# A change to a kernel

A Trainium2 kernel in Tile for eight cores. Each change is traced through the code before it is run; then its result is given, and at the end why.

## The inputs

From the reference program:

~~~python
kernel_name = 'mk_metaformer_d2_conv_nchw128_f904db'
~~~

The reference program's inputs, by name, type and shape, before any split over the cores:

~~~text
x: bfloat16 [32, 128, 32, 32]
L0_conv_gamma: bfloat16 [128]
L0_conv_beta: bfloat16 [128]
L0_conv_w_in: bfloat16 [256, 128]
L0_conv_b_in: bfloat16 [256]
L0_conv_w_ih: bfloat16 [512, 256]
L0_conv_b_ih: bfloat16 [512]
L0_conv_w_hh: bfloat16 [512, 512]
L0_conv_b_hh: bfloat16 [512]
L0_conv_w_out: bfloat16 [128, 512]
L0_conv_b_out: bfloat16 [128]
L0_ffn_router_w: bfloat16 [128, 8]
L0_ffn_router_b: bfloat16 [8]
L0_ffn_expert_w: bfloat16 [8, 128, 128]
L0_ffn_expert_b: bfloat16 [8, 128]
L1_conv_kernel: bfloat16 [128, 9, 1, 128]
L1_conv_bias: bfloat16 [128]
L1_ffn_W: bfloat16 [128, 128]
L1_ffn_V: bfloat16 [128, 128]
L1_ffn_gamma: bfloat16 [128]
L1_ffn_beta: bfloat16 [128]
~~~

## The kernel

This version passes the check below. Lines that stand in the diff are not repeated here, as marked.

~~~python
from contextlib import ExitStack
import concourse.bass as bass
from concourse import mybir
from concourse.masks import make_identity
F32, F16, BF = mybir.dt.float32, mybir.dt.float16, mybir.dt.bfloat16
I32 = mybir.dt.int32
AF = mybir.ActivationFunctionType
ALU = mybir.AluOpType
AX = mybir.AxisListType
# ... lines 10 to 15 stand in the diff
    return {"x": (("core_a", "core_b", "hbm"), None, None, None)}
def kernel(tc, ins, outs):
    nc = tc.nc
    mm, act, dve, pool = nc.tensor.matmul, nc.scalar.activation, nc.vector, nc.gpsimd
# ... lines 20 to 80 stand in the diff
            pl = ps()
            plv = pl[:, 0:64].rearrange("p (j e) -> p j e", j=4)
# ... lines 83 to 113 stand in the diff
        win = kp.tile([128, 256], F32, name="win")
        wv1 = kp.tile([128, 2, 128], BF, name="wv1")
        for k in range(4):
            p = ps()
            for m in range(4):
                mm(p[:, m * 128:(m + 1) * 128], lhsT=wbig[:, m, k * 128:(k + 1) * 128], rhs=idb[:], start=True, stop=True)
            nc.any.tensor_copy(whh[:, k, :], p[:])
        for k in range(2):
            p = ps()
            for m in range(4):
                mm(p[:, m * 128:(m + 1) * 128], lhsT=wih_r[:, m, k * 128:(k + 1) * 128], rhs=idb[:], start=True, stop=True)
            nc.any.tensor_copy(wih[:, k, :], p[:])
        p = ps()
        for k in range(4):
            mm(p[:, k * 128:(k + 1) * 128], lhsT=wout_r[:, k * 128:(k + 1) * 128], rhs=idb[:], start=True, stop=True)
        nc.any.tensor_copy(wou[:].rearrange("p a b -> p (a b)"), p[:])
        p = ps()
        for m in range(2):
            mm(p[:, m * 128:(m + 1) * 128], lhsT=win_r[:, m, :], rhs=idb[:], start=True, stop=True)
        mm(p[:, 256:384], lhsT=w1r[:], rhs=idb[:], start=True, stop=True)
        mm(p[:, 384:512], lhsT=v1r[:], rhs=idb[:], start=True, stop=True)
        nc.any.tensor_copy(win[:], p[:, 0:256])
        nc.any.tensor_copy(wv1[:].rearrange("p a b -> p (a b)"), p[:, 256:512])
        w1T, v1T = wv1[:, 0, :], wv1[:, 1, :]
        sm = kp.tile([128, 16], F32, name="sm")
        dve.tensor_copy(sm[:], smb[:])
        bg = kp.tile([128, 4], F32, name="bg")
        dve.tensor_tensor(out=bg[:], in0=sm[:, 4:8], in1=sm[:, 8:12], op=ALU.add)
        ncb = kp.tile([128, 1], F32, name="ncb")
        dve.tensor_scalar(out=ncb[:], in0=sm[:, 13:14], scalar1=-1.0, scalar2=None, op0=ALU.mult)
        prb = ps()
        mm(prb[:, 0:8], lhsT=one[0:1, :], rhs=rb1[:], start=True, stop=True)
        dve.tensor_tensor(out=rbp[:], in0=rbp[:], in1=prb[:, None, 0:8].broadcast_to([128, 4, 8]), op=ALU.add)
        flg = kp.tile([1, 2], I32, name="flg")
        pvv = ps()
        mm(pvv[:, 0:128], lhsT=v1r[:], rhs=v1r[:], start=True, stop=True)
        vab = wk.tile([128, 128], F32, name="vab")
        vrs = kp.tile([128, 1], F32, name="vrs")
        act(vab[:], pvv[:, 0:128], AF.Abs, accum_out=vrs[:])
        vgt = kp.tile([128, 1], BF, name="vgt")
        dve.tensor_scalar(out=vgt[:], in0=vrs[:], scalar1=1.21, scalar2=None, op0=ALU.is_gt)
        pvf = ps()
        mm(pvf[0:1, 0:1], lhsT=vgt[:], rhs=one[:, 0:1], start=True, stop=True)
        dve.tensor_copy(flg[:, 1:2], pvf[0:1, 0:1])
        def allreduce(part, tag):
            every = kp.tile([128, 8, 2], F32, name="every" + tag)
            tot = kp.tile([128, 2], F32, name="tot" + tag)
            with tc.collective(replica_groups=GROUPS, shared_outs=[every[:]], sems=1) as cc:
                (recv,) = cc.sems
                inc = cc.remote_dma_broadcast_einops(every[:], part[:], remote_sem=recv, repeat="R p f -> S p R f")
                cc.wait_inc(recv, inc, acquire=[every[:]])
            dve.tensor_reduce(out=tot[:], in_=every[:].rearrange("p r f -> p f r"), axis=AX.X, op=ALU.add)
            return tot
        def bn_affine(tot, g, b, tag):
            mv = kp.tile([128, 6], F32, name="mv" + tag)
            dve.tensor_tensor(out=mv[:, 2:3], in0=tot[:, 0:1], in1=tot[:, 0:1], op=ALU.mult)
            dve.tensor_tensor(out=mv[:, 2:3], in0=tot[:, 1:2], in1=mv[:, 2:3], op=ALU.subtract)
            dve.tensor_scalar(out=mv[:, 2:3], in0=mv[:, 2:3], scalar1=0.0, scalar2=1e-5, op0=ALU.max, op1=ALU.add)
            pool.tensor_tensor(out=mv[:, 3:4], in0=mv[:, 2:3], in1=nh[:, 0:1], op=ALU.pow)
            dve.tensor_tensor(out=mv[:, 3:4], in0=mv[:, 3:4], in1=g, op=ALU.mult)
            dve.tensor_tensor(out=mv[:, 4:5], in0=tot[:, 0:1], in1=mv[:, 3:4], op=ALU.mult)
            dve.tensor_tensor(out=mv[:, 5:6], in0=b, in1=mv[:, 4:5], op=ALU.subtract)
            return mv[:, 3:4], mv[:, 5:6]
        part0 = kp.tile([128, 2], F32, name="part0")
        mv2 = kp.tile([128, 2], F32, name="mv2")
        dve.bn_aggr(mv2[:], bst[:].rearrange("p j s -> p (j s)"))
        dve.tensor_scalar(out=part0[:, 0:1], in0=mv2[:, 0:1], scalar1=0.125, scalar2=None, op0=ALU.mult)
        dve.scalar_tensor_tensor(out=part0[:, 1:2], in0=mv2[:, 0:1], scalar=mv2[:, 0:1], in1=mv2[:, 1:2], op0=ALU.mult, op1=ALU.add)
        dve.tensor_scalar(out=part0[:, 1:2], in0=part0[:, 1:2], scalar1=0.125, scalar2=None, op0=ALU.mult)
        tot0 = allreduce(part0, "0")
        a0, c0 = bn_affine(tot0, sm[:, 0:1], sm[:, 1:2], "0")
        wz = kp.tile([128, 256], F16, name="wz")
        dve.tensor_scalar(out=wz[:], in0=win[:], scalar1=a0, scalar2=None, op0=ALU.mult)
        pb = ps()
        for m in range(2):
# ... lines 189 to 227 stand in the diff
                mm(acc[m // 2][:, m % 2, :], lhsT=whh[:, k, m * 128:(m + 1) * 128], rhs=hin[k // 2][:, k % 2, :],
                   start=False, stop=last, skip_group_check=True)
            for k in range(2):
                for m in range(4):
                    w(k, m)
            for s in range(2):
                for k in (2, 3):
# ... lines 235 to 327 stand in the diff
        mm(pf[0:1, 0:1], lhsT=vb[:], rhs=one[:, 0:1], start=True, stop=True)
# ... lines 329 to 357 stand in the diff
            xc, plv = center(xv)
            pr_ = spread(rstd(plv, 1e-5, F16))
            dve.tensor_tensor(out=xl[:], in0=pr_[:], in1=xc[:], op=ALU.mult)
            pq = ps()
            mm(pq[:], lhsT=w1T, rhs=xl[:], start=True, stop=True)
            dst = wxp[:, 8:8 + 4096].rearrange("c (i t) -> c i t", i=4)[:, :, b * 128:(b + 1) * 128]
            act(dst, pq[:].rearrange("c (i t) -> c i t", i=4), AF.Copy, accum_out=w12[:, 0, b:b + 1])
# ... lines 365 to 371 stand in the diff
                    pcv = pr.tile([128, 2, 32], F32, name="accA" if g == 0 else "accB")
                    for k in range(9):
# ... lines 374 to 383 stand in the diff
        dve.tensor_reduce(out=part1[:], in_=w12[:], axis=AX.X, op=ALU.add)
        dve.tensor_scalar(out=part1[:], in0=part1[:], scalar1=1.0 / 32768, scalar2=None, op0=ALU.mult)
        tot1 = allreduce(part1, "1")
        a1, c1 = bn_affine(tot1, sm[:, 14:15], sm[:, 15:16], "1")
        for b in range(8):
            v = wxp[:, 8 + b * 512:8 + (b + 1) * 512]
            if b % 2:
                act(v, v, AF.Identity, bias=c1, scale=a1)
# ... lines 392 to 399 stand in the diff
            if yin is None:
                act(yout, src, AF.Sigmoid)
                return
            pa = pr.tile([128, 256], F32, name="accA" if g == 0 else "accB")
            mm(pa[:], lhsT=idh[:], rhs=src, start=True, stop=False)
            mm(pa[:], lhsT=v1T, rhs=yin, start=False, stop=True)
            act(yout, pa[:], AF.Sigmoid)
        def vout(g, p):
            sl = slice(2048 * g + p, 2048 * (g + 1), 8)
            dve.tensor_tensor(out=outb[:].rearrange("c i t -> c (i t)")[:, sl], in0=x2[:].rearrange("c i t -> c (i t)")[:, sl],
                              in1=ym[g][:, p, :], op=ALU.add)
        yin = [None, None]
        for p_ in range(8):
            for g in range(2):
                vstep(g, p_, True, yin[g], yw[g][p_ % 2][:])
                yin[g] = yw[g][p_ % 2][:]
        for g in range(2):
            dve.memset(yin[g].rearrange("p (i k) -> p i k", k=128)[:, :, 0:1], 0.0)
        for p_ in range(8):
            for g in range(2):
                vstep(g, p_, False, yin[g], ym[g][:, p_, :])
                yin[g] = ym[g][:, p_, :]
                vout(g, p_)
        redo1 = nc.values_load(flg[:, 1:2], min_val=0, max_val=128)
        with tc.If(redo1 > 0):
            with tc.For_i(0, 127, 1):
                cur = [None, None]
                for g in range(2):
                    y0 = yw[g][0]
                    dve.tensor_copy(y0[:, 1:256], ym[g][:, 7, 0:255])
                    dve.memset(y0[:].rearrange("p (i k) -> p i k", k=128)[:, :, 0:1], 0.0)
                    cur[g] = y0[:]
                for p_ in range(8):
                    for g in range(2):
                        vstep(g, p_, False, cur[g], ym[g][:, p_, :])
                        cur[g] = ym[g][:, p_, :]
            for p_ in range(8):
                for g in range(2):
                    vout(g, p_)
        with tc.tile_pool(name="rv", bufs=2) as rv:
            for i in range(4):
                every = rv.tile([128, 8, 1024], BF, name="rcv")
                with tc.collective(replica_groups=GROUPS, shared_outs=[every[:]], sems=1) as cc:
                    (recv,) = cc.sems
                    inc = cc.remote_dma_broadcast_einops(every[:], outb[:, i, :], remote_sem=recv, repeat="R p f -> S p R f")
# ... lines 445 to 447 stand in the diff
~~~

## The check

Each version is built for the chip and then run in the instruction-level simulator with its race detector on. The run must end, and the outputs must be finite and agree with the reference within bounds. A version can fail by a data race, a semaphore race, a deadlock, NaN or inf, wrong values, a read of memory that it has not written, or a refusal by the build. The simulator fills memory that was never written with NaN and refuses most reads of bytes that still belong to an earlier tile. Tile gives a tile its slot at its first write; tiles of one tag take their slots in the order in which the code first writes them, while other ready work may be reordered; a deadlock over slots is found when the kernel is built. The race detector takes semaphore waits and drains, with what follows from them, as order. Queue order serves between TensorE's matmuls and transposes, except in the row-tile case below; on another engine it does not order a compute instruction's write after an earlier compute instruction's read, whatever the distance. It also counts as data races, when nothing orders them, two engines on one PSUM bank and 32-partition quadrant, reads included; two matmuls from different row tiles of one tiling mode into one bank and quadrant; and two Pool instructions in which different Q7 cores both read or both write the same 16 partitions, the cores being counted from each operand's start partition. A wait on an engine's compute instruction covers its earlier compute instructions. Most reads of SBUF or PSUM bytes last written under another tensor's name are refused, padding included.

## Change 1, to the kernel above

~~~diff
--- before.py
+++ after.py
@@ -10,6 +10,7 @@
 PSUM = bass.MemoryType.PSUM
 GROUPS = [list(range(8))]
 WARM = 28
+L, NC_ = 64, 64
 TOL = 2.0 ** -7
 SM = dict(gamma=0, beta=1, b_in=2, b_ih=4, b_hh=8, b_out=12, cb=13, g1=14, b1=15)
 def input_shard_spec():
@@ -20,61 +21,67 @@
     out = outs[0]
     with tc.tile_pool(name="keep", bufs=1) as kp, tc.tile_pool(name="wk", bufs=2) as wk, \
             tc.tile_pool(name="pr", bufs=2, space=PSUM) as pr, tc.tile_pool(name="pw", bufs=4, space=PSUM) as pw:
+        late = ExitStack()
         rnn_scope = ExitStack()
         rn = rnn_scope.enter_context(tc.tile_pool(name="rnn", bufs=1))
+        dr = rnn_scope.enter_context(tc.tile_pool(name="dr", bufs=3, space=bass.MemoryType.DRAM))
+        pre_scope = ExitStack()
+        pre = pre_scope.enter_context(tc.tile_pool(name="pre", bufs=1))
         def ps():
             return pw.tile([128, 512], F32, name="w")
         x_sb = kp.tile([128, 4096], BF, name="x_sb")
         for i in range(4):
             nc.sync.dma_start(out=x_sb[:, i * 1024:(i + 1) * 1024], in_=ins["x"][i].rearrange("c h w -> c (h w)"))
+        idf = kp.tile([128, 128], F32, name="idf")
+        make_identity(nc, idf[:])
         smb = kp.tile([128, 16], BF, name="smb")
-        for key, name, n in (("gamma", "L0_conv_gamma", 1), ("beta", "L0_conv_beta", 1), ("b_in", "L0_conv_b_in", 2),
-                             ("b_ih", "L0_conv_b_ih", 4), ("b_hh", "L0_conv_b_hh", 4), ("b_out", "L0_conv_b_out", 1),
-                             ("cb", "L1_conv_bias", 1), ("g1", "L1_ffn_gamma", 1), ("b1", "L1_ffn_beta", 1)):
-            nc.gpsimd.dma_start(out=smb[:, SM[key]:SM[key] + n], in_=ins[name].rearrange("(j p) -> p j", p=128))
-        wbig = rn.tile([128, 4, 512], BF, name="wbig")
+        for n_, (key, name, n) in enumerate((
+                ("gamma", "L0_conv_gamma", 1), ("beta", "L0_conv_beta", 1), ("b_in", "L0_conv_b_in", 2),
+                ("b_ih", "L0_conv_b_ih", 4), ("b_hh", "L0_conv_b_hh", 4), ("b_out", "L0_conv_b_out", 1),
+                ("cb", "L1_conv_bias", 1), ("g1", "L1_ffn_gamma", 1), ("b1", "L1_ffn_beta", 1))):
+            pool.dma_start(out=smb[:, SM[key]:SM[key] + n], in_=ins[name].rearrange("(j p) -> p j", p=128))
+        wbig = pre.tile([128, 4, 512], BF, name="wbig")
         nc.scalar.dma_start(out=wbig[:], in_=ins["L0_conv_w_hh"].rearrange("(m p) k -> p m k", p=128))
-        win_r = rn.tile([128, 2, 128], BF, name="win_r")
+        win_r = pre.tile([128, 2, 128], BF, name="win_r")
         nc.scalar.dma_start(out=win_r[:], in_=ins["L0_conv_w_in"].rearrange("(m p) k -> p m k", p=128))
-        wih_r = rn.tile([128, 4, 256], BF, name="wih_r")
+        wih_r = pre.tile([128, 4, 256], BF, name="wih_r")
         nc.scalar.dma_start(out=wih_r[:], in_=ins["L0_conv_w_ih"].rearrange("(m p) k -> p m k", p=128))
-        wout_r = rn.tile([128, 512], BF, name="wout_r")
+        wout_r = pre.tile([128, 512], BF, name="wout_r")
         nc.scalar.dma_start(out=wout_r[:], in_=ins["L0_conv_w_out"][:, :])
         rw = kp.tile([128, 8], BF, name="rw")
-        nc.gpsimd.dma_start(out=rw[:], in_=ins["L0_ffn_router_w"][:, :])
+        nc.sync.dma_start(out=rw[:], in_=ins["L0_ffn_router_w"][:, :])
         rb1 = kp.tile([1, 8], BF, name="rb1")
-        nc.gpsimd.dma_start(out=rb1[:], in_=ins["L0_ffn_router_b"].rearrange("(o e) -> o e", o=1))
+        nc.sync.dma_start(out=rb1[:], in_=ins["L0_ffn_router_b"].rearrange("(o e) -> o e", o=1))
         ew = kp.tile([128, 8, 128], BF, name="ew")
         nc.sync.dma_start(out=ew[:], in_=ins["L0_ffn_expert_w"].rearrange("e d c -> d e c"))
-        eb = kp.tile([8, 128], BF, name="eb")
-        nc.gpsimd.dma_start(out=eb[:], in_=ins["L0_ffn_expert_b"][:, :])
+        eb = kp.tile([128, 128], BF, name="eb")
+        dve.memset(eb[:], 0.0)
+        nc.sync.dma_start(out=eb[8:16, :], in_=ins["L0_ffn_expert_b"][:, :])
         ck = kp.tile([128, 9, 128], BF, name="ck")
         nc.sync.dma_start(out=ck[:], in_=ins["L1_conv_kernel"].rearrange("c k o d -> c (k o) d"))
         w1r = kp.tile([128, 128], BF, name="w1r")
         nc.sync.dma_start(out=w1r[:], in_=ins["L1_ffn_W"][:, :])
         v1r = kp.tile([128, 128], BF, name="v1r")
         nc.sync.dma_start(out=v1r[:], in_=ins["L1_ffn_V"][:, :])
-        idf = kp.tile([128, 128], F32, name="idf")
-        make_identity(nc, idf[:])
         idb = kp.tile([128, 128], BF, name="idb")
         idh = kp.tile([128, 128], F16, name="idh")
         dve.tensor_copy(idb[:], idf[:])
         dve.tensor_copy(idh[:], idf[:])
         cen = kp.tile([128, 128], BF, name="cen")
         dve.tensor_scalar(out=cen[:], in0=idf[:], scalar1=1.0 / 128, scalar2=None, op0=ALU.subtract)
-        avg = kp.tile([128, 128], BF, name="avg")
-        pool.memset(avg[:], 1.0 / 128)
+        avg = kp.tile([128, 1], BF, name="avg")
+        dve.memset(avg[:], 1.0 / 128)
         one = kp.tile([128, 128], BF, name="one")
-        pool.memset(one[:], 1.0)
+        dve.memset(one[:], 1.0)
         rbp = kp.tile([128, 4, 8], F32, name="rbp")
         for e in range(8):
-            pool.memset(rbp[:, :, e:e + 1], -1e-6 * e)
-        nh = kp.tile([128, 4], F32, name="nh")
-        pool.memset(nh[:], -0.5)
+            dve.memset(rbp[:, :, e:e + 1], -1e-6 * e)
+        nh = kp.tile([128, 32], F32, name="nh")
+        dve.memset(nh[:], -0.5)
         def center(xs, stat_rhs=None):
             pc = ps()
             mm(pc[:], lhsT=cen[:], rhs=xs, start=True, stop=True)
-            xc = wk.tile([128, 512], F16, name="xc")
+            xc = wk.tile([128, 512], F16, name="xc", bufs=4)
             act(xc[:], pc[:], AF.Copy)
             sq = wk.tile([128, 512], BF, name="sq")
             act(sq[:], pc[:], AF.Square)
@@ -83,31 +90,53 @@
             for j in range(4):
                 if stat_rhs is not None:
                     mm(plv[:, j, 0:8], lhsT=xc[:, j * 128:(j + 1) * 128], rhs=stat_rhs, start=True, stop=True)
-                mm(plv[:, j, 8:9], lhsT=sq[:, j * 128:(j + 1) * 128], rhs=avg[:, 0:1], start=True, stop=True)
+                mm(plv[:, j, 8:9], lhsT=sq[:, j * 128:(j + 1) * 128], rhs=avg[:], start=True, stop=True)
             return xc, plv
         def rstd(plv, eps, dt):
             v = wk.tile([128, 4], F32, name="v4")
             dve.tensor_scalar(out=v[:], in0=plv[:, :, 8], scalar1=eps, scalar2=None, op0=ALU.add)
             r = wk.tile([128, 4], dt, name="r4" + ("h" if dt == F16 else "f"))
-            pool.tensor_tensor(out=r[:], in0=v[:], in1=nh[:], op=ALU.pow)
+            pool.tensor_tensor(out=r[:], in0=v[:], in1=nh[:, 0:4], op=ALU.pow)
             return r
         def spread(r):
             pr_ = ps()
             for j in range(4):
                 mm(pr_[:, j * 128:(j + 1) * 128], lhsT=r[:, j:j + 1].broadcast_to([128, 128]), rhs=idh[:], start=True, stop=True)
             return pr_
-        xg = rn.tile([128, 32, 4, 130], F16, name="xg")
-        pool.memset(xg[:, :, :, 0:2], 0.0)
-        ln0 = rn.tile([128, 32, 128], F16, name="ln0")
+        xg = rn.tile([128, 64, 4, 66], F16, name="xg")
+        dve.memset(xg[:, :, :, 0:2], 0.0)
+        gt = [kp.tile([128, 512], F16, name=f"gt{i}") for i in range(2)]
+        for i in range(2):
+            dve.memset(gt[i][:], 0.0)
+        ln0 = rn.tile([128, 64, 64], F16, name="ln0")
         bst = kp.tile([128, 8, 6], F32, name="bst")
+        xc0 = pre.tile([128, 8, 512], F16, name="xc0")
+        sq0 = pre.tile([128, 8, 512], BF, name="sq0")
+        v0 = kp.tile([128, 32], F32, name="v0")
+        r0 = kp.tile([128, 32], F16, name="r0")
+        pl0 = [pr.tile([128, 16], F32, name="accA"), pr.tile([128, 16], F32, name="accB")]
         for j in range(8):
-            xc, plv = center(x_sb[:, j * 512:(j + 1) * 512])
-            pr_ = spread(rstd(plv, 1e-6, F16))
-            dst = ln0[:, :, 16 * j:16 * (j + 1)].rearrange("c p k -> c k p")
-            dve.tensor_tensor(out=dst, in0=pr_[:].rearrange("c (k p) -> c k p", p=32),
-                              in1=xc[:].rearrange("c (k p) -> c k p", p=32), op=ALU.mult)
+            pc = ps()
+            mm(pc[:], lhsT=cen[:], rhs=x_sb[:, j * 512:(j + 1) * 512], start=True, stop=True)
+            if j % 2:
+                act(xc0[:, j], pc[:], AF.Copy)
+            else:
+                dve.tensor_copy(xc0[:, j], pc[:])
+            act(sq0[:, j], pc[:], AF.Square)
+            for i in range(4):
+                c = 4 * (j % 4) + i
+                mm(pl0[j // 4][:, c:c + 1], lhsT=sq0[:, j, i * 128:(i + 1) * 128], rhs=avg[:], start=True, stop=True)
+            if j % 4 == 3:
+                sl = slice(16 * (j // 4), 16 * (j // 4) + 16)
+                dve.tensor_scalar(out=v0[:, sl], in0=pl0[j // 4][:], scalar1=1e-6, scalar2=None, op0=ALU.add)
+                pool.tensor_tensor(out=r0[:, sl], in0=v0[:, sl], in1=nh[:, 0:16], op=ALU.pow)
         for j in range(8):
-            dve.bn_stats(bst[:, j, :], ln0[:, 4 * j:4 * j + 4, :].rearrange("c p k -> c (p k)"))
+            pr_ = spread(r0[:, 4 * j:4 * j + 4])
+            dve.tensor_tensor(out=ln0[:, :, 8 * j:8 * (j + 1)].rearrange("c p k -> c k p"),
+                              in0=pr_[:].rearrange("c (k p) -> c k p", p=64),
+                              in1=xc0[:, j].rearrange("c (k p) -> c k p", p=64), op=ALU.mult)
+        for j in range(8):
+            dve.bn_stats(bst[:, j, :], ln0[:, 8 * j:8 * j + 8, :].rearrange("c p k -> c (p k)"))
         whh = kp.tile([128, 4, 512], BF, name="whh")
         wih = kp.tile([128, 2, 512], BF, name="wih")
         wou = kp.tile([128, 4, 128], BF, name="wou")
@@ -189,39 +218,43 @@
             mm(pb[:, m:m + 1], lhsT=win[:, m * 128:(m + 1) * 128], rhs=c0, start=True, stop=True)
         bz = kp.tile([128, 2], F32, name="bz")
         dve.tensor_tensor(out=bz[:], in0=pb[:, 0:2], in1=sm[:, 2:4], op=ALU.add)
-        HA = rn.tile([128, 32, 2, 128], F16, name="HA")
-        HB = rn.tile([128, 32, 2, 128], F16, name="HB")
-        t2 = kp.tile([128, 32, 128], F16, name="t2")
-        lnb = kp.tile([128, 32, 128], F16, name="lnb")
-        hwA = [kp.tile([128, 2, 128], F16, name=f"hwA{i}") for i in range(2)]
-        hwB = [kp.tile([128, 2, 128], F16, name=f"hwB{i}") for i in range(2)]
+        pre_scope.close()
+        rn2 = rnn_scope.enter_context(tc.tile_pool(name="rnn2", bufs=1, reuse_waits="tile"))
+        HA = rn2.tile([128, L, 2, NC_], F16, name="HA")
+        HB = rn2.tile([128, L, 2, NC_], F16, name="HB")
+        t2 = kp.tile([128, L, NC_], F16, name="t2")
+        lnb = kp.tile([128, L, NC_], F16, name="lnb")
+        hwA = [kp.tile([128, 2, NC_], F16, name=f"hwA{i}") for i in range(2)]
+        hwB = [kp.tile([128, 2, NC_], F16, name=f"hwB{i}") for i in range(2)]
         def gates(q):
             inp = wk.tile([128, 2, 512], F16, name="inp")
             for m in range(2):
                 pz = ps()
-                mm(pz[:], lhsT=wz[:, m * 128:(m + 1) * 128], rhs=ln0[:, 4 * q:4 * q + 4, :], start=True, stop=True)
+                mm(pz[:], lhsT=wz[:, m * 128:(m + 1) * 128], rhs=ln0[:, 8 * q:8 * q + 8, :], start=True, stop=True)
                 th = wk.tile([128, 512], F32, name="th")
                 act(th[:], pz[:], AF.Tanh, bias=bz[:, m:m + 1])
                 dve.scalar_tensor_tensor(out=inp[:, m, :], in0=pz[:], scalar=bz[:, m:m + 1], in1=th[:],
                                          op0=ALU.add, op1=ALU.subtract)
+            yield
             for m in range(4):
                 pg = ps()
                 for k in range(2):
                     mm(pg[:], lhsT=wih[:, k, m * 128:(m + 1) * 128], rhs=inp[:, k, :], start=k == 0, stop=k == 1)
-                dst = xg[:, 4 * q:4 * q + 4, m, 2:130]
-                src = pg[:].rearrange("c (p k) -> c p k", p=4)
+                dst = xg[:, 8 * q:8 * q + 8, m, 2:66]
+                src = pg[:].rearrange("c (p k) -> c p k", p=8)
                 if m == 0:
                     act(dst, src, AF.Identity, bias=bg[:, m:m + 1])
                 else:
                     dve.tensor_scalar(out=dst, in0=src, scalar1=bg[:, m:m + 1], scalar2=None, op0=ALU.add)
+                yield
         def step(p, shift, hin, hout):
             o = 1 if shift else 2
-            g = xg[:, p, :, o:o + 128]
+            g = xg[:, p, :, o:o + NC_]
             if hin is None:
                 act(hout[0], g[:, 0:2, :], AF.Tanh)
                 act(hout[1], g[:, 2:4, :], AF.Tanh)
                 return
-            acc = [pr.tile([128, 2, 128], F32, name="accA"), pr.tile([128, 2, 128], F32, name="accB")]
+            acc = [pr.tile([128, 2, NC_], F32, name="accA"), pr.tile([128, 2, NC_], F32, name="accB")]
             for s in range(2):
                 mm(acc[s][:], lhsT=idh[:], rhs=g[:, 2 * s:2 * s + 2, :], start=True, stop=False, skip_group_check=True)
             def w(k, m, last=False):
@@ -235,93 +268,120 @@
                     for m in (2 * s, 2 * s + 1):
                         w(k, m, k == 3)
                 act(hout[s], acc[s][:], AF.Tanh)
-        def post(b):
-            P = slice(4 * b, 4 * b + 4)
+        def post(b, by_dma):
+            P = slice(8 * b, 8 * b + 8)
             po = ps()
             for k in range(4):
                 h = (HA if k < 2 else HB)[:, P, k % 2, :]
                 mm(po[:], lhsT=wou[:, k, :], rhs=h, start=k == 0, stop=k == 3)
-            t = wk.tile([128, 512], F16, name="t")
-            dve.scalar_tensor_tensor(out=t[:].rearrange("c (p k) -> c p k", p=4), in0=po[:].rearrange("c (p k) -> c p k", p=4),
-                                     scalar=sm[:, 12:13], in1=x_sb[:].rearrange("c (k p) -> c p k", p=32)[:, P, :],
+            t = wk.tile([128, 512], F16, name="t", bufs=4)
+            dve.scalar_tensor_tensor(out=t[:].rearrange("c (p k) -> c p k", p=8), in0=po[:].rearrange("c (p k) -> c p k", p=8),
+                                     scalar=sm[:, 12:13], in1=x_sb[:].rearrange("c (k p) -> c p k", p=L)[:, P, :],
                                      op0=ALU.add, op1=ALU.add)
+            yield 1
             xc, plv = center(t[:], rw[:])
+            yield 1
             rs = rstd(plv, 1e-5, F32)
             lg = wk.tile([128, 4, 8], F32, name="lg")
             dve.tensor_tensor(out=lg[:], in0=plv[:, :, 0:8], in1=rs[:, :, None].broadcast_to([128, 4, 8]), op=ALU.mult)
-            pool.tensor_tensor(out=lg[:], in0=lg[:], in1=rbp[:], op=ALU.add)
+            dve.tensor_tensor(out=lg[:], in0=lg[:], in1=rbp[:], op=ALU.add)
             m8 = wk.tile([128, 4, 8], F32, name="m8")
             for j in range(4):
                 dve.max(m8[:, j, :], lg[:, j, :])
             s2 = wk.tile([128, 4, 1], F32, name="s2")
-            pool.tensor_tensor(out=s2[:], in0=m8[:, :, 0:1], in1=m8[:, :, 1:2], op=ALU.add)
+            dve.tensor_tensor(out=s2[:], in0=m8[:, :, 0:1], in1=m8[:, :, 1:2], op=ALU.add)
             u = wk.tile([128, 4, 8], F32, name="u")
-            pool.tensor_scalar(out=u[:], in0=lg[:], scalar1=2.0, scalar2=None, op0=ALU.mult)
-            pool.tensor_tensor(out=u[:], in0=u[:], in1=s2[:].broadcast_to([128, 4, 8]), op=ALU.subtract)
+            dve.scalar_tensor_tensor(out=u[:], in0=lg[:], scalar=2.0, in1=s2[:].broadcast_to([128, 4, 8]), op0=ALU.mult, op1=ALU.subtract)
             mk = wk.tile([128, 4, 8], F32, name="mk")
             dve.tensor_tensor(out=mk[:], in0=lg[:], in1=m8[:, :, 1:2].broadcast_to([128, 4, 8]), op=ALU.is_ge)
             act(u[:], u[:], AF.Sigmoid)
-            gg = wk.tile([128, 4, 16], F16, name="gg")
-            pool.tensor_tensor(out=mk[:], in0=mk[:], in1=u[:], op=ALU.mult)
-            pool.tensor_copy(gg[:, :, 8:16], mk[:])
-            pool.tensor_tensor(out=gg[:, :, 0:8], in0=mk[:], in1=rs[:, :, None].broadcast_to([128, 4, 8]), op=ALU.mult)
+            gg = wk.tile([128, 4, 16], F16, name="gg", bufs=3)
+            dve.tensor_tensor(out=gg[:, :, 8:16], in0=mk[:], in1=u[:], op=ALU.mult)
+            dve.tensor_tensor(out=gg[:, :, 0:8], in0=gg[:, :, 8:16], in1=rs[:, :, None].broadcast_to([128, 4, 8]), op=ALU.mult)
+            yield 4
             pt = ps()
             for j in range(4):
-                mm(pt[0:8, j * 128:(j + 1) * 128], lhsT=gg[:, j, 8:16], rhs=idh[:], start=True, stop=True)
-            gt = wk.tile([8, 512], F16, name="gt")
-            act(gt[:], pt[0:8, :], AF.Copy)
+                mm(pt[0:16, j * 128:(j + 1) * 128], lhsT=gg[:, j, :], rhs=idh[:], start=True, stop=True)
+            act(gt[b % 2][0:16, :], pt[0:16, :], AF.Copy)
+            if by_dma:
+                dg = dr.tile([8, 512], F16, name="dg")
+                nc.sync.dma_start(out=dg[:], in_=gt[b % 2][0:8, :])
+                ga = wk.tile([128, 8, 512], F16, name="ga")
+                nc.sync.dma_start(out=ga[:].rearrange("p e t -> p (e t)"),
+                                  in_=dg[:].rearrange("(o e) t -> o (e t)", o=1).broadcast_to([128, 4096]))
+                yield 5
+            pes = []
+            for e in range(8):
+                pe = wk.tile([128, 512], F16, name=f"pe{e}")
+                if by_dma:
+                    g_ = ga[:, e, :]
+                else:
+                    pg = ps()
+                    for j in range(4):
+                        mm(pg[:, j * 128:(j + 1) * 128], lhsT=gg[:, j, e:e + 1].broadcast_to([128, 128]), rhs=idh[:],
+                           start=True, stop=True)
+                    g_ = pg[:]
+                dve.tensor_tensor(out=pe[:], in0=g_, in1=xc[:], op=ALU.mult)
+                pes.append(pe)
+                if e % 4 == 3:
+                    yield 1
             py = ps()
-            mm(py[:], lhsT=eb[:], rhs=gt[:], start=True, stop=False)
+            mm(py[:], lhsT=eb[:], rhs=gt[b % 2][:], start=True, stop=False)
             for e in range(8):
-                pg = ps()
-                for j in range(4):
-                    mm(pg[:, j * 128:(j + 1) * 128], lhsT=gg[:, j, e:e + 1].broadcast_to([128, 128]), rhs=idh[:],
-                       start=True, stop=True)
-                pe = wk.tile([128, 512], F16, name="pe", bufs=3)
-                dve.tensor_tensor(out=pe[:], in0=pg[:], in1=xc[:], op=ALU.mult)
-                mm(py[:], lhsT=ew[:, e, :], rhs=pe[:], start=False, stop=e == 7)
+                mm(py[:], lhsT=ew[:, e, :], rhs=pes[e][:], start=False, stop=e == 7)
             t2b = t2[:, P, :].rearrange("c p k -> c (p k)")
             dve.tensor_tensor(out=t2b, in0=py[:], in1=t[:], op=ALU.add)
+            yield 1
             xc2, plv2 = center(t2b)
-            pr2 = spread(rstd(plv2, 1e-6, F16))
+            yield 1
+            r2 = rstd(plv2, 1e-6, F16)
+            yield 1
+            pr2 = spread(r2)
             lt = wk.tile([128, 512], F16, name="lt")
             dve.tensor_tensor(out=lt[:], in0=pr2[:], in1=xc2[:], op=ALU.mult)
             pool.tensor_scalar(out=lnb[:, P, :].rearrange("c p k -> c (p k)"), in0=lt[:], scalar1=sm[:, 13:14], scalar2=None, op0=ALU.add)
-        first_q = (32 - WARM) // 4
-        order = list(range(first_q, 8)) + list(range(first_q))
-        gates(order[0])
-        gates(order[1])
-        nxt = 2
+        slots = {}
+        def run(gen, slot, at_most=None):
+            slots.setdefault(slot, []).append(gen)
+        def flush(slot):
+            for gen in slots.pop(slot, ()):
+                wait = next(gen, -1)
+                if wait != -1:
+                    run(gen, slot + (wait or 1))
+        def zero_first(h):
+            dve.memset(h.rearrange("p a (i k) -> p a i k", k=16)[:, :, :, 0:1], 0.0)
+        order = [4, 5, 6, 7, 0, 1, 2, 3]
+        for g in gates(order[0]):
+            pass
+        for n_, at in zip(order[1:], (0, 5, 10, 15, 21, 27, 34)):
+            run(gates(n_), at)
         hin = None
         for i in range(WARM):
             hout = (hwA[i % 2][:], hwB[i % 2][:])
-            with tc.high_priority():
-                step(32 - WARM + i, True, hin, hout)
+            step(L - WARM + i, True, hin, hout)
             hin = hout
-            if i % 4 == 1 and nxt < 8:
-                gates(order[nxt])
-                nxt += 1
-        while nxt < 8:
-            gates(order[nxt])
-            nxt += 1
-        h0 = (kp.tile([128, 2, 128], F16, name="h0A"), kp.tile([128, 2, 128], F16, name="h0B"))
+            flush(i)
+        h0 = (kp.tile([128, 2, NC_], F16, name="h0A"), kp.tile([128, 2, NC_], F16, name="h0B"))
         for s in range(2):
             dve.tensor_copy(h0[s][:], hin[s])
-            dve.memset(h0[s][:].rearrange("p a (i k) -> p a i k", k=32)[:, :, :, 0:1], 0.0)
+            zero_first(h0[s][:])
         guess = hin
         hin = (h0[0][:], h0[1][:])
-        for p_ in range(32):
+        for p_ in range(L):
             hout = (HA[:, p_, :, :], HB[:, p_, :, :])
-            with tc.high_priority():
-                step(p_, False, hin, hout)
+            step(p_, False, hin, hout)
             hin = hout
-            if p_ % 4 == 3:
-                post(p_ // 4)
-        df = kp.tile([128, 2, 2, 127], F32, name="df")
+            if p_ % 8 == 7:
+                run(post(p_ // 8, p_ < L - 8), WARM + p_)
+            flush(WARM + p_)
+        for i in range(WARM + L, max(slots) + 60):
+            flush(i)
+        assert not slots
+        df = kp.tile([128, 2, 2, NC_ - 1], F32, name="df")
         vm = kp.tile([128, 1], F32, name="vm")
         vb = kp.tile([128, 1], BF, name="vb")
         for s in range(2):
-            dve.tensor_tensor(out=df[:, s], in0=guess[s][:, :, 1:128], in1=hin[s][:, :, 0:127], op=ALU.subtract)
+            dve.tensor_tensor(out=df[:, s], in0=guess[s][:, :, 1:NC_], in1=hin[s][:, :, 0:NC_ - 1], op=ALU.subtract)
         dve.tensor_reduce(out=vm[:], in_=df[:].rearrange("p a b c -> p (a b c)"), axis=AX.X, op=ALU.max, apply_absolute_value=True)
         dve.tensor_scalar(out=vb[:], in0=vm[:], scalar1=TOL, scalar2=None, op0=ALU.is_le)
         pf = ps()
@@ -329,29 +389,30 @@
         dve.tensor_scalar(out=flg[:, 0:1], in0=pf[0:1, 0:1], scalar1=127.5, scalar2=None, op0=ALU.is_lt)
         redo0 = nc.values_load(flg[:, 0:1], min_val=0, max_val=1)
         with tc.If(redo0 > 0):
-            with tc.For_i(0, 31, 1):
-                hs = (h0[0], h0[1])
+            with tc.For_i(0, 15, 1):
                 for s in range(2):
-                    dve.tensor_copy(hs[s][:, :, 1:128], (HA, HB)[s][:, 31, :, 0:127])
-                    dve.memset(hs[s][:].rearrange("p a (i k) -> p a i k", k=32)[:, :, :, 0:1], 0.0)
+                    dve.tensor_copy(h0[s][:, :, 1:NC_], (HA, HB)[s][:, L - 1, :, 0:NC_ - 1])
+                    zero_first(h0[s][:])
                 cur = (h0[0][:], h0[1][:])
-                for p_ in range(32):
+                for p_ in range(L):
                     ho = (HA[:, p_, :, :], HB[:, p_, :, :])
                     step(p_, False, cur, ho)
                     cur = ho
             for b in range(8):
-                post(b)
+                for _ in post(b, False):
+                    pass
         rnn_scope.close()
+        l1 = late.enter_context(tc.tile_pool(name="l1", bufs=1))
         cin = [[kp.tile([128, 2, 40], BF, name=f"cin{g}{i}") for i in range(2)] for g in range(2)]
         for g in range(2):
             for i in range(2):
                 pool.memset(cin[g][i][:], 0.0)
-        x2 = kp.tile([128, 4, 1024], F16, name="x2")
-        wxp = kp.tile([128, 8 + 4096], F16, name="wxp")
+        x2 = l1.tile([128, 4, 1024], F16, name="x2")
+        wxp = l1.tile([128, 8 + 4096], F16, name="wxp")
         pool.memset(wxp[:, 0:8], 0.0)
         w12 = kp.tile([128, 2, 8], F32, name="w12")
-        lrow = lnb[:].rearrange("c p (i k) -> c i k p", k=32)
-        trow = t2[:].rearrange("c p (i k) -> c i k p", k=32)
+        def row(a, g, r):
+            return a[:, 32 * (r % 2):32 * (r % 2) + 32, :].rearrange("c p (i k) -> c i k p", k=16)[:, 2 * g:2 * g + 2, r // 2, :]
         def tail(b):
             xv = x2[:, :, b * 128:(b + 1) * 128]
             xl = wk.tile([128, 512], F16, name="xl")
@@ -365,7 +426,7 @@
             jk = wk.tile([128, 512], BF, name="jk")
             act(jk[:], pq[:], AF.Square, accum_out=w12[:, 1, b:b + 1])
         for g in range(2):
-            dve.tensor_scalar(out=cin[g][0][:, :, 4:36], in0=lrow[:, 2 * g:2 * g + 2, 0, :], scalar1=sm[:, 13:14], scalar2=None, op0=ALU.subtract)
+            dve.tensor_scalar(out=cin[g][0][:, :, 4:36], in0=row(lnb, g, 0), scalar1=sm[:, 13:14], scalar2=None, op0=ALU.subtract)
         for r in range(32):
             for g in range(2):
                 with tc.high_priority():
@@ -374,10 +435,10 @@
                         mm(pcv[:], lhsT=ck[:, k, :], rhs=cin[g][r % 2][:, :, k:k + 32], start=k == 0, stop=k == 8)
                     if r < 31:
                         dve.scalar_tensor_tensor(out=cin[g][(r + 1) % 2][:, :, 4:36], in0=pcv[:], scalar=ncb[:],
-                                                 in1=lrow[:, 2 * g:2 * g + 2, r + 1, :], op0=ALU.max, op1=ALU.add)
+                                                 in1=row(lnb, g, r + 1), op0=ALU.max, op1=ALU.add)
                 y = wk.tile([128, 2, 32], F32, name="y", bufs=4)
                 act(y[:], pcv[:], AF.Relu, bias=sm[:, 13:14])
-                pool.tensor_tensor(out=x2[:, 2 * g:2 * g + 2, r * 32:(r + 1) * 32], in0=trow[:, 2 * g:2 * g + 2, r, :], in1=y[:], op=ALU.add)
+                pool.tensor_tensor(out=x2[:, 2 * g:2 * g + 2, r * 32:(r + 1) * 32], in0=row(t2, g, r), in1=y[:], op=ALU.add)
             if r % 4 == 3:
                 tail(r // 4)
         part1 = kp.tile([128, 2], F32, name="part1")
@@ -392,8 +453,8 @@
             else:
                 dve.tensor_scalar(out=v, in0=v, scalar1=a1, scalar2=c1, op0=ALU.mult, op1=ALU.add)
         yw = [[kp.tile([128, 256], F16, name=f"yw{g}{i}") for i in range(2)] for g in range(2)]
-        ym = [kp.tile([128, 8, 256], F16, name=f"ym{g}") for g in range(2)]
-        outb = kp.tile([128, 4, 1024], BF, name="outb")
+        ym = [l1.tile([128, 8, 256], F16, name=f"ym{g}") for g in range(2)]
+        outb = l1.tile([128, 4, 1024], BF, name="outb")
         def vstep(g, p, shift, yin, yout):
             o = (0 if shift else 8) + p + 2048 * g
             src = wxp[:, o:o + 2041:8]
@@ -445,3 +506,4 @@
                     cc.wait_inc(recv, inc, acquire=[every[:]])
                 dst = out.rearrange("(r i) c h w -> c i r (h w)", i=4)[:, i]
                 nc.sync.dma_start(out=dst, in_=every[:])
+        late.close()
~~~

### Trace

1. The hunks in order.
- Header: `L, NC_ = 64, 64`; `WARM = 28` stays.
- Pools: `pre` (SBUF, closed early), `dr` (DRAM, `bufs=3`), `late`, later `rnn2`.
- Loads and constants: raw weights move to `pre`; `eb` becomes [128,128], zeroed, with DMA rows 8:16; `avg` is [128,1], `nh` [128,32]; memsets move to DVE; `xc` has 4 slots.
- Stage 0: `xg` [128,64,4,66], two zeroed `gt`, `ln0` [128,64,64], `xc0`, `sq0`, `pl0` on accA/accB.
- RNN: 64 positions by 64 chunks; `gates` and `post` become generators.
- `post`: gate rows go through `gt`, `dg`, `ga`; `pe0..7` tags; bias through padded `eb`.
- Driver: `slots`, `run`, `flush`; no high priority.
- Redo: 15 trips with post undeferred.
- Tail: `l1` pool, `row()` indexing, `late.close()`.

2. Do the pools nest and fit? `rn`, `dr`, then `pre`; `pre_scope.close()` comes before `rnn2`, so the order is last in, first out. Per partition, `xg` is 64*4*66*2 = 33792 bytes and `ln0` 8192; HA and HB are 16384 each and replace 24064 bytes of `pre`. The large `wk` tags are `ga` 2*8192 and `pe` 8*2*1024. With `kp` near 50 KiB the sum stays near 185 KiB, far enough from the roughly 208 KiB that the Trainium skill's SBUF page gives as usable. PSUM: accA and accB with 2 slots are 4 banks, `w` 4 banks; 8 in all.

3. Is `pre` data read after its close? `wbig`, `win_r`, `wih_r` and `wout_r` feed the transposes before `pb`; `xc0` and `sq0` end in the stage 0 loops. `w1r` and `v1r` are in `kp`. The later uses read `whh`, `wih`, `wou`, `win`. Nothing from `pre` outlives it.

4. Is stage 0 indexed right? For j = 0, columns 0..3 of `pl0[0]`; j = 3, columns 12..15, then `v0[:, 0:16]`; j = 7 fills `pl0[1]` 12..15, then `v0[:, 16:32]`. All 16 columns of each tile are written before the DVE read. `spread(r0[:, 4 * j:4 * j + 4])` matches block j. Tokens are k*64 + p; a block of 512 holds 8 chunks, written to `ln0[:, :, 8j:8j+8]`. Consistent.

5. Is the padded bias product right? `pt[0:16]` takes all 16 columns of `gg`; rows 8..15 are the gates, matching `eb[8:16]`. Rows 0..7 meet zero rows of `eb`, and rows 16..127 of `gt` were memset to zero. `ga` reads `gt` rows 0:8, gates times rstd, as the former per-expert broadcast did. Values agree.

6. Can `gt[b % 2]` be overwritten before use? Post b starts at slot s = 35 + 8b. Its parts run at s, s+1, s+2, s+6 (`gt`), s+11, s+12, s+13 (`py`), s+14, s+15, s+16. Post b+2 writes `gt` at s+22, later than s+13 in code order. The last post skips the DMA: s = 91, `gt[1]` at 97; post 5 used it at 88.

7. Does tag `w` jam? The tightest place is slots 97 and 98: post 6 allocates its `pl` in 97, and post 7, earlier in the list of slot 98, writes four `pg` tiles before post 6's `rstd` reads `pl`. Three slots remain free for `pg4..pg6`, and `pg4` is released after its multiply. Even under strict rotation, `rstd` depends only on `pl` and is ready work that may go ahead. No cycle shows.

8. Does every step find its `xg` columns written? The warm-up does `step(L - WARM + i, True, hin, hout)`, thus p = 36 + i. `gates(q)` writes `xg[:, 8 * q:8 * q + 8, m, 2:66]`. `gates(4)` is run to the end first and covers p = 32..39, which serves i = 0, 1, 2, 3. At i = 4, p = 40, which belongs to `gates(5)`.

9. When does `gates(5)` write p = 40? It is queued by `run(gates(n_), at)` with at = 0. In the loop, `step` comes first and `flush(i)` last. `flush(0)` runs to the first bare `yield`, after `inp` only; the value is None, so `run(gen, slot + (wait or 1))` puts it in slot 1. The inner `yield` stands inside `for m in range(4)`. So `flush(1)` writes m = 0, `flush(2)` m = 1, `flush(3)` m = 2, and `flush(4)` m = 3.

10. The trip i = 4 traces `step(40, ...)` before `flush(4)`. `step` does `g = xg[:, p, :, o:o + NC_]` with o = 1, and `mm(acc[s][:], lhsT=idh[:], rhs=g[:, 2 * s:2 * s + 2, :], ...)` for s = 1 reads m = 2 and m = 3, columns 1..64. Column 1 at m = 3 is zero from `dve.memset(xg[:, :, :, 0:2], 0.0)`. Columns 2..64 at m = 3 have no earlier writer; only that memset and `gates` write `xg`. The dependency tracked between them is a write after a read, so the scheduler must keep the read first. The read meets never-written bytes on every schedule.

11. Are the other gates late too? q = 6 starts at 5, m = 3 at 9, first needed p = 48 at i = 12. q = 7 starts at 10, done at 14, needed at 20. q = 0 done at 19, needed at 28. q = 1 done at 25, needed at 36. q = 2 done at 31, needed at 44. q = 3 starts at 34, done at 38, needed at 52. Only q = 5 misses, by one flush.

12. Remaining places. `row(a, g, r)` takes p = 32*(r%2)+k, chunk r//2 of 16 per image: token 64*(r//2) + 32*(r%2) + k = 32r + k, right. The redo count of 15 fits 16 chunks per image. `outb` is read by broadcasts before `late.close()`. `reuse_waits="tile"` is unprinted builder behaviour and is left aside.

13. Weighing: the fault of steps 9 and 10 is certain, since code order alone fixes it. The simulator holds NaN in those bytes, so the matter is a read of `xg[:, 40, 3, 2:65]` before any write; NaN in `acc[1]` would be only its consequence. The forecast is a failure as a read of unwritten memory, with NaN on the way as the nearest other name for it.

Verdict before the run: it reads memory that it has not written, or goes out of bounds (chance of passing: 4 in 100).

### Result

The version read memory that it had not written, or went out of bounds.

~~~text
concourse.bass_interp.WorkerFailure: Worker process crashed during simulation: 1 (exit code 1), 2 (exit code 1), 3 (exit code 1), 4 (exit code 1), 5 (exit code 1), 6 (exit code 1), 7 (exit code 1), 8 (exit code 1)
Worker 1 raised RuntimeError: Attempt to read data for sbuf tensor xg_178 (id: 27) accessed memory that's partially uninitialized
(The other workers' errors are in this exception's `raised`, and on stderr.)
~~~

## Trying a fix

Steps 9 and 10 found it: the refused tensor `xg_178` is the tile `xg`, partially uninitialized because `step(40, ...)` reads `xg[:, 40, 3, 2:65]` before `flush(4)` writes it. `gates(5)` must finish in `flush(3)`, so its first part has to run before trip 0.

~~~diff
--- before.py
+++ after.py
@@ -354,6 +354,7 @@
         for g in gates(order[0]):
             pass
-        for n_, at in zip(order[1:], (0, 5, 10, 15, 21, 27, 34)):
+        for n_, at in zip(order[1:], (-1, 5, 10, 15, 21, 27, 34)):
             run(gates(n_), at)
+        flush(-1)
         hin = None
         for i in range(WARM):
~~~

`flush(-1)` builds `inp` for `gates(5)` and queues it in slot 0; `flush(0)` to `flush(3)` then write m = 0 to 3, before trip 4 reads p = 40. Two `inp` slots hold `gates(4)` and `gates(5)`, and `gates(6)` starts in slot 5, so no jam follows. No space is added. The risk is a second fault in the rest of the large change that the early crash hid. Chance of passing: 82 in 100.

The patched version passed the check.

The pass confirms that finishing `gates(5)` in `flush(3)` removes the read of unwritten bytes; the patched version was not run on a chip. It cures the fault, since trip 4 now reads real values. It gives up the deferral of the `inp` part past trip 0. The try's "must finish in `flush(3)`" and "has to run before trip 0" are too strong: they hold only for this loop order and these yields, and calling `flush(i)` ahead of `step` in the warm-up loop would also put m = 3 first, in `flush(4)`.

## Why change 1 failed

The check names a read of memory that the version has not written as a way to fail; and between a read and a write of the same bytes of a tile, as here in `xg`, code order fixes which access comes first. Before the change, `gates` was a plain function, and `gates(order[0])` and `gates(order[1])` both ran whole ahead of the loop, so the first eight warm-up positions were complete. Later calls followed at `i % 4 == 1`, each whole in one trip.

On a chip the matmul would take stale SBUF bytes. These feed the warm-up guess, which also seeds the main sweep through `h0`. `df` compares the guess with the last states of that sweep, and if they differ by more than `TOL` the block under `tc.If(redo0 > 0)` recomputes the states over 15 trips. Whether the output suffers, above all from stale NaN, is not run and not settled by the code.

The trace in hindsight. The forecast was right, and steps 8 to 10 decided it. The counts of step 11 hold: q = 6, 7, 0, 1, 2, 3 are done at 9, 14, 19, 25, 31, 38 against reads at 12, 20, 28, 36, 44, 52. The byte sums (33792, 8192, 24064) and the `post` slots also check.

Step 7 left slot rotation to an argument about ready work, and step 12 left `reuse_waits="tile"` aside. The run reached the simulator, so neither stopped the build, and the patched version keeps both and passes. The trace named no second fault, and none showed.

To carry over. When straight-line producer code becomes a generator driven by slots, write for each piece the flush that emits its last write and the loop trip that first reads it, and note which of the two is traced first within one trip; here the read comes before the flush.
